# A change to a kernel

A Trainium2 kernel in Tile. Each change is traced through the code before it is run; then its result is given, and at the end why.

## The inputs

From the reference program:

~~~python
kernel_name = 'mk_cond_resid_d1_seqx_r2_324d77'
_drawn_inputs = setup_inputs
def setup_inputs(seed: int=0):
    np.random.seed(seed)
    _w = jnp.asarray
    def _rec_inputs():
        import jax
        import jax.numpy as jnp
        _rk = jax.random.key(seed)
        x = 7.22e-05 + 1 * jax.random.normal(jax.random.fold_in(_rk, 1), (16, 512, 1024), jnp.float32)
        _lenS = 512 - jax.random.randint(jax.random.fold_in(_rk, 7), (16,), 0, max(1, 512 // 4) + 1, jnp.int32)
        _lenS2 = 512 - jax.random.randint(jax.random.fold_in(_rk, 8), (16,), 0, max(1, 512 // 4) + 1, jnp.int32)
        cond_2048 = jax.random.bernoulli(jax.random.fold_in(_rk, 11), 0.5063, (16, 1024)).astype(jnp.float32)
        return (x, cond_2048)
    x, cond_2048 = _rec_inputs()
    def _L0_cond_setup():
        import jax, jax.numpy as jnp
        import numpy as np
        NH = 8
        NEG = -1e+30
        key = jax.random.key(seed)
        k1, k2, k3, k4 = jax.random.split(key, 4)
        B, D, T = (4, 512, 1024)
        x = jax.random.normal(k1, (B, D, T), dtype=jnp.float32)
        mask = jax.random.randint(k2, (B, T), 0, 2).astype(jnp.float32)
        lim = float(np.sqrt(6.0 / (D + D)))
        Wq = jax.random.uniform(k3, (D, D), dtype=jnp.float32, minval=-lim, maxval=lim)
        Wo = jax.random.uniform(k4, (D, D), dtype=jnp.float32, minval=-lim, maxval=lim)
        return {'x': x, 'mask': mask, 'Wq': Wq, 'Wo': Wo}
    _L0_cond_all = _L0_cond_setup()
    _L0_cond_in = {k: v for k, v in _L0_cond_all.items() if k in ('Wq', 'Wo')}
    del _L0_cond_all
    return {'x': x, 'cond_2048': cond_2048, 'L0_cond_Wq': _L0_cond_in['Wq'], 'L0_cond_Wo': _L0_cond_in['Wo']}
def setup_inputs(seed=0):
    import zlib
    import numpy as np
    out = dict(_drawn_inputs(seed))
    spreads = {}
    factors = {}
    for name, (base, spread) in spreads.items():
        noise = np.random.default_rng([zlib.crc32(name.encode()), seed]).standard_normal(out[name].shape)
        drawn = base * np.exp(spread * noise) if base else spread * noise
        out[name] = jnp.asarray(drawn.astype(out[name].dtype))
    for name, factor in factors.items():
        out[name] = (out[name] * factor).astype(out[name].dtype)
    return out
~~~

## The kernel

This version passes the check below. Parts that the changes do not touch are left out, as marked.

~~~python
from contextlib import ExitStack, contextmanager
import numpy as np
import concourse.bacc as bacc
import concourse.bass as bass
import concourse.tile as tile
from concourse import mybir
from concourse.bass_utils import run_bass_kernel_spmd
from concourse.masks import make_identity
F32 = mybir.dt.float32
F32R = mybir.dt.float32r
F16 = mybir.dt.float16
I32 = mybir.dt.int32
AF = mybir.ActivationFunctionType
ALU = mybir.AluOpType
AX = mybir.AxisListType
PS = bass.MemoryType.PSUM
P = 128
D = 512
T = 1024
H = 8
DK = 64
NP = H // 2
DC = D // P
TB = T // P
SCALE = 0.125
NEG = -1.0e30
C = 544
CT = C - 512
CX = 560
HG = H // 2
NB = TB + 1
NMIN = 384
MMAX = 18.0
LIFT = 15 * float(np.log(2.0))
MMIN = 2.0 ** -13
SX = 256.0
SW = 4096.0
XMAX = 32768.0
WMAX = 16384.0
HPO = 300
RATE = 0.75
MOST = 1.3
class Fast:
    def __init__(self, ctx, tc, x, x_nat, mask_t, wq_t, wo_t, out):
# ... lines 45 to 49 left out
        pool = lambda name, bufs, **k: ctx.enter_context(tc.tile_pool(name=name, bufs=bufs, **k))
# ... lines 51 to 55 left out
        self.S = self.ps_s.tile([P, 5 * 512], F32, tag="s", name="pss")
        self.st = {}
# ... lines 58 to 66 left out
    def sb(self, shape, dt, tag, bufs=1):
        return self.one.tile(shape, dt, tag=tag, bufs=bufs, name=tag)
    def pm(self, shape):
        return self.ps_m.tile(shape, F32, tag="m", name="pm")
    def then(self, i):
        if self.last_pe is not None:
            self.tc.add_manual_dep(i.ins, self.last_pe.name,
                                   mybir.DependencyInfo(mybir.DependencyClass.NoSync, mybir.DependencyReason.DATA),
                                   reason="products keep the order of the text")
        self.last_pe = self.pe = i.ins
        return i
    def mm(self, out, lhsT, rhs, start=True, stop=True):
        return self.then(self.nc.tensor.matmul(out, lhsT=lhsT, rhs=rhs, start=start, stop=stop))
    def tr(self, out, x, ident):
        return self.then(self.nc.tensor.transpose(out, x, ident))
    def setup(self, mask_t):
        nc, const = self.nc, self.const
        B = self.B
        fixed = self.fixed = lambda name, shape, dt=F32: const.tile(shape, dt, name=name)
# ... lines 86 to 93 left out
        def iota(name, shape, pattern, base=0, mult=0, dt=F32):
            t = fixed(name, shape, dt)
            nc.gpsimd.iota(t, pattern=pattern, base=base, channel_multiplier=mult,
                           allow_small_or_imprecise_dtypes=True)
            return t
# ... lines 99 to 155 left out
    def load(self, name, c, half=None, after=None):
        if name not in self.w:
            self.w[name] = tuple(self.fixed("w" + name + k, [P, DC, D], F16) for k in "hl")
        cols = slice(0, D) if half is None else slice(half * D // 2, (half + 1) * D // 2)
        raw = self.sb([P, D], F32, "xa", 16)[:, cols]
        self.once(self.nc.sync.dma_start(out=raw, in_=self.src[name][c * P:(c + 1) * P, cols]), after)
        self.raw[name, c, half] = raw, cols
    def split(self, name, c, half=None):
        self.drip(("s", name), 0.65, lambda: self.split_now(name, c, half))
    def split_now(self, name, c, half):
        nc = self.nc
        raw, cols = self.raw[name, c, half]
        hi, lo = (w[:, c, cols] for w in self.w[name])
        with self.behind(*self.exp):
            nc.scalar.activation(hi, raw, AF.Copy, scale=SW)
        nc.vector.scalar_tensor_tensor(lo, raw, SW, hi, ALU.mult, ALU.subtract)
# ... lines 172 to 193 left out
    def permute(self):
        nc, B = self.nc, self.B - 2
        at, mh = self.at16, self.later16
        each = self.sb([P, B, TB, B], F16, "ch")
        self.once(nc.vector.tensor_tensor(each, at.unsqueeze(2).broadcast_to([P, B, TB, B]),
                                mh.rearrange("p b j -> p j b").unsqueeze(1).broadcast_to([P, B, TB, B]), ALU.mult), self.beat)
        with nc.allow_low_precision(reason="one of the terms is 0 or 1, the others are 0"):
            nc.vector.tensor_reduce(self.later16, each, AX.X, ALU.add)
    def active(self, b0, b1):
        nc = self.nc
        if b0:
            mh = self.later16[:, b0 - 2:b1 - 2]
            self.act = mh, mh
            return
        B = b1 - b0
        mb = self.sb([P, B, TB], F32, "sc", 3)
        nc.vector.tensor_scalar(mb, self.mt[:, b0:b1], 0.5, None, ALU.is_gt)
        mh = self.sb([P, B, TB], F16, "mh")
        nc.vector.tensor_copy(mh, mb)
        self.act = mb, mh
    def slots(self, b0, b1):
        nc = self.nc
        B = b1 - b0
        NC = B * TB
# ... lines 218 to 254 left out
    def facts(self, b0, b1):
        self.facts_sums(b0, b1)
        self.facts_end(b0, b1)
    def facts_sums(self, b0, b1):
        nc = self.nc
        B = b1 - b0
# ... lines 261 to 275 left out
    def facts_end(self, b0, b1):
        nc = self.nc
        B = b1 - b0
        ok = self.ok[:, b0:b1]
        t = self.sb([P, B], F32, "sc", 3)
        pe = self.pm([P, B])
        self.mm(pe, lhsT=self.on16, rhs=self.whole_masks, start=True, stop=True)
        with self.hurry():
            nc.vector.tensor_scalar(t, pe, float(T), None, ALU.is_equal)
        nc.vector.tensor_tensor(ok, ok, t, ALU.mult)
    def hot(self, b):
        nc = self.nc
        self.drip(("h", b), 1.2, lambda: self.hot_now(b))
    def hot_now(self, b):
        nc = self.nc
        ol = self.st[b]["ol"] = self.sb([P, TB, P], F16, "tmp", 2)
        lo = self.lo[:, b]
        nc.vector.tensor_tensor(ol, self.io128.unsqueeze(1).broadcast_to([P, TB, P]),
                                lo.unsqueeze(2).broadcast_to([P, TB, P]), ALU.is_equal)
    def index(self, b):
# ... lines 296 to 305 left out
        with self.behind(i):
            group = self.group[b]
            if b == group[-1] and self.kept[b] > 512:
                s["tails"] = self.sb([P, 1], I32, "tails", 3)
                for k, o in enumerate(group):
                    nc.vector.tensor_copy(s["tails"][k * CT:(k + 1) * CT], self.st[o]["idx"][:CT, 4:5])
            A = s["A"] = self.wide[b]
# ... lines 313 to 318 left out
    def behind(self, *ins):
        with ExitStack() as st:
            for i in ins:
                st.enter_context(self.tc.issue_after(i))
            yield
    def once(self, dma, after):
        if after is not None:
            self.tc.add_manual_dep(dma.ins, after.name,
                                   mybir.DependencyInfo(mybir.DependencyClass.Sync, mybir.DependencyReason.DATA),
                                   reason="other transfers come first")
    def warm(self, n):
        t = self.pm([P, P])
        for _ in range(n):
            self.mm(t, lhsT=self.on16, rhs=self.on16)
    def post(self, transfer, before=None, urgent=True):
        if self.paced:
            (self.urgent if urgent else self.spare).append([before, transfer])
        else:
            if before:
                before()
            transfer()
    def drip(self, key, cost, f):
        if self.paced:
            self.line.append((key, cost, f))
        else:
            f()
    def need(self, key):
        last = max((k for k, x in enumerate(self.line) if x[0] == key), default=-1)
        for _ in range(last + 1):
            self.credit -= self.line[0][1]
            self.line.pop(0)[2]()
    def after(self, t):
        self.credit = min(self.credit + RATE * t, MOST)
        while self.line and self.line[0][1] <= self.credit:
            self.credit -= self.line[0][1]
            self.line.pop(0)[2]()
    def issue(self):
        line = self.urgent or self.spare
        if line:
            before, transfer = line.pop(0)
            if before:
                before()
            transfer()
        if self.spare and self.spare[0][0]:
            self.spare[0][0]()
            self.spare[0][0] = None
    def rows(self, idx, tile):
        n = idx.shape[0]
        with self.behind(*self.pool):
            dma = self.nc.gpsimd.indirect_dma_start(out=tile[:n], out_offset=None, in_=self.x,
                                                    in_offset=bass.IndirectOffsetOnAxis(ap=idx, axis=0))
        self.once(dma, self.beat)
        self.pool = [dma.ins]
        return tile
    def gather(self, b, j):
        self.post(lambda: self.gather_now(b, j))
    def gather_now(self, b, j):
        s = self.st[b]
        if j < 4:
            s["xa"].append(self.rows(s["idx"][:, j:j + 1], self.sb([P, D], F32, "xa", 16)))
        else:
            s["xt"] = self.rows(s["idx"][:s["A"] - 512, 4:5], self.sb([P, D], F32, "xt"))
    def start(self, b):
        s = self.st[b] = {"xa": [], "hl": [], "v": [], "c": [], "xm": [], "ps": {}, "edge": {}, "parts": []}
        s["ms2"] = self.sb([P, 2 * DC], F32, "ms2", 2)
    def load_half(self, b, k, after=None):
        c, h = k // 2, k % 2
        t = self.sb([P, T // 2], F32, *((("xm", 2), ("ub", 3), ("xi", 8), ("xi", 8))[k // 2 if b < 2 else 0]))
        self.once(self.nc.sync.dma_start(out=t, in_=self.x_nat[b, c * P:(c + 1) * P, h * T // 2:(h + 1) * T // 2]), after)
        self.st[b]["xm"].append(t)
    def sum_half(self, b, k):
        self.drip(("x", b), 0.7, lambda: self.sum_now(b, k))
    def sum_now(self, b, k):
        s = self.st[b]
        with self.behind(*self.exp):
            self.nc.scalar.activation(s["xm"][k], s["xm"][k], AF.Copy, accum_out=s["ms2"][:, k:k + 1])
    def load_all(self, b, c, after=None):
        if c == 0:
            self.st[b]["row"] = self.nc.values_load(self.first_row[0:1, b - 2:b - 1], engines=[mybir.EngineType.SP], min_val=0,
                                                    max_val=self.B - 1, skip_runtime_bounds_check_because="a rank's batch is one of all")
        t = self.sb([P, T], F32, "xm", 2)
        src = self.x_nat[bass.ds(self.st[b]["row"], 1), c * P:(c + 1) * P, :].rearrange("o p t -> (o p) t")
        self.once(self.nc.sync.dma_start(out=t, in_=src), after)
        self.st[b]["xm"].append(t)
    def hurry(self):
        return self.tc.high_priority(offset=HPO)
    def xsplit(self, dst, src, scaled=False):
        nc = self.nc
        with self.hurry():
            if scaled:
                nc.vector.tensor_copy(self.xh[dst], src)
                nc.vector.tensor_tensor(self.xl[dst], src, self.xh[dst], ALU.subtract)
            else:
                nc.scalar.activation(self.xh[dst], src, AF.Copy, scale=SX)
                self.last_xs = nc.vector.scalar_tensor_tensor(self.xl[dst], src, SX, self.xh[dst], ALU.mult, ALU.subtract).ins
    def range_x(self, b, c):
        self.drip(("r", b), 0.65, lambda: self.range_now(b, c))
    def range_now(self, b, c):
        nc, s = self.nc, self.st[b]
        if c == 0:
            s["top4"] = self.sb([P, DC], F32, "top4", 2)
        self.once(nc.vector.tensor_reduce(s["top4"][:, c:c + 1], self.xh[:, c, :s["A"] + 1], AX.X, ALU.max, apply_absolute_value=True),
                  self.beat)
        if c == DC - 1:
            nc.vector.tensor_reduce(self.big[:, b:b + 1], s["top4"], AX.X, ALU.max)
    def range_w(self, name, c):
        self.drip(("w", name), 0.65, lambda: self.range_w_now(name, c))
    def range_w_now(self, name, c):
        k = self.B + DC * "qo".index(name) + c
        self.once(self.nc.vector.tensor_reduce(self.big[:, k:k + 1], self.w[name][0][:, c, :], AX.X, ALU.max, apply_absolute_value=True),
                  self.beat)
    def ranges(self):
        nc, B = self.nc, self.B
        ok = self.sb([P, B + 2 * DC], F16, "okr")
        nc.vector.tensor_scalar(ok[:, :B], self.big[:, :B], XMAX, None, ALU.is_le)
        nc.vector.tensor_scalar(ok[:, B:], self.big[:, B:], WMAX, None, ALU.is_le)
        pe = self.pm([P, B + 2 * DC])
        self.mm(pe, lhsT=self.on16, rhs=ok)
        least = self.sb([P, 1], F32, "okl")
        nc.vector.tensor_reduce(least, pe, AX.X, ALU.min)
        nc.vector.tensor_scalar(least, least, float(P), None, ALU.is_equal)
        nc.vector.tensor_scalar(self.ok, self.ok, least, None, ALU.mult)
    def xt(self, b, k):
        nc, s = self.nc, self.st[b]
        A = s["A"]
# ... lines 444 to 446 left out
        if n:
            x = s["xa"][k] if k < 4 else s["xt"]
            if b == 0:
                if k > 2:
# ... lines 451 to 462 left out
    def turn_x(self, b, k, n, x):
        nc, s = self.nc, self.st[b]
        hs = s["hs"][:n, k:k + 1]
        t = self.sb([P, 2, D], F16, "xs", 2)
        with self.behind(*self.exp):
            nc.scalar.activation(t[:n, 0], x[:n], AF.Copy, scale=hs)
        nc.vector.scalar_tensor_tensor(t[:n, 1], x[:n], hs, t[:n, 0], ALU.mult, ALU.subtract)
        nc.sync.dma_start(out=self.X[:, :, k * P:k * P + n], in_=t[:n].rearrange("p k d -> p (k d)"), transpose=True)
    def mean_x(self, b):
        nc, s = self.nc, self.st[b]
        A = s["A"]
        if b and A < self.wide[b - 1]:
            nc.gpsimd.memset(self.X[:, :, A + 1:A + 2], 0.0)
        ms = self.sb([P, DC], F32, "ms", 2)
        m = s["ms2"].rearrange("p (c h) -> p c h", h=2)
        if b < 2:
            with self.behind(s["at"]):
                nc.vector.tensor_tensor(ms, m[:, :, 0], m[:, :, 1], ALU.add)
        nc.vector.tensor_scalar(ms, ms if b < 2 else s["ms2"][:, :DC], SX / T, None, ALU.mult)
        self.xsplit((slice(None), slice(None), A), ms, True)
    def query(self, b, e, g):
        nc, s = self.nc, self.st[b]
        A = s["A"]
        if e == 0 and g == 0:
            self.need(("x", b))
        if g == 0:
            s["hl"].append(self.sb([P, 2, CX], F16, "hl", 6))
            if e == 0:
                s["mq"] = self.sb([P, DC], F32, "mq", 3)
# ... lines 492 to 508 left out
    def value(self, b, e):
# ... lines 510 to 520 left out
        else:
            t = self.sb([P, 2, 4, P], F16, "v16", 2)
            for k in range(2):
                nc.sync.dma_start(out=t[:, k], in_=hl[:, k, :512], transpose=True)
            s["parts"].append(t)
            s["v"].append(v)
            return
        s["v"].append(v)
        self.squares(b, e)
    def value_sum(self, b, e):
        s = self.st[b]
        def add():
            self.once(self.nc.vector.tensor_tensor(s["v"][e], s["parts"][e][:, 0], s["parts"][e][:, 1], ALU.add), self.beat)
        def square():
            with self.behind(*self.exp):
                self.squares(b, e)
        self.drip(("v", b, e), 0.65, add)
        self.drip(("v", b, e), 0.65, square)
    def squares(self, b, e):
        nc, s = self.nc, self.st[b]
        v = s["v"][e]
        sq = self.sb([P, 4 * P], F32, "tmp", 2)
        nc.scalar.activation(sq, v.rearrange("p k d -> p (k d)"), AF.Square)
        nc.vector.tensor_reduce(s["sd"][:, e, :], sq.rearrange("p (k d) -> p k d", d=DK), AX.X, ALU.add)
    def tails(self, b, es):
        nc, s = self.nc, self.st[b]
        A, n = s["A"], s["nt"]
        if not n:
            return
        if "tk" not in s:
            s["tk"] = self.sb([P, NP * 4 * CT], F16, "tk", 2)[:, :NP * 4 * n].rearrange("p (e t n) -> p e t n", e=NP, t=2)
            s["vt"] = self.sb([P, NP, P], F16, "vt", 2)
            s["sdt"] = self.sb([P, NP, 2], F32, "sdt", 2)
            s["hitt"] = self.sb([P, 1], F32, "hitt", 3)
            nc.vector.tensor_tensor(s["hitt"], self.tokt[n], self.n[:, b:b + 1], ALU.is_lt)
        for e in es:
            self.drip(("t", b), 0.6, lambda e=e: self.tail(b, e))
    def tail(self, b, e):
        nc, s = self.nc, self.st[b]
        A, n = s["A"], s["nt"]
        edge = s["edge"][e] = self.sb([P, 4, 2 * (C - 512)], F16, "edge", 6)[:, :, :2 * n].rearrange("p (h t) n -> p h t n", h=2)
        for h, at in enumerate((A - 2 * n, 0)):
            nc.vector.tensor_scalar(edge[:, h], s["hl"][e][:, :, at:at + 2 * n], self.half[:, h:h + 1], None, ALU.mult)
        nc.vector.tensor_tensor(s["tk"][:, e].rearrange("p t (h n) -> p t h n", h=2),
                                s["hl"][e][:, :, 512:512 + n].unsqueeze(2).broadcast_to([P, 2, 2, n]),
                                self.half.unsqueeze(1).unsqueeze(3).broadcast_to([P, 2, 2, n]), ALU.mult)
    def tail_value(self, b, es):
        nc, s = self.nc, self.st[b]
        n = s["nt"]
        if not n:
            return
        self.need(("t", b))
        pv = self.pm([P, len(es), P])
        for k, e in enumerate(es):
            for u in range(CT // n):
                self.mm(pv[u * 4 * n:(u + 1) * 4 * n, k, :], lhsT=s["tk"][:, e].rearrange("p t n -> p (t n)"), rhs=self.id16)
        g = slice(es[0], es[-1] + 1)
        nc.scalar.copy(s["vt"][:, g], pv)
        sq = self.sb([P, NP, P], F32, "tmp", 2)[:, :len(es)]
        nc.vector.tensor_tensor(sq, s["vt"][:, g], s["vt"][:, g], ALU.mult)
        t = self.sb([P, NP], F32, "sdu", 2)[:, :len(es)]
        nc.vector.tensor_reduce(t, sq, AX.X, ALU.add)
        nc.vector.tensor_tensor(s["sdt"][:, g], t.unsqueeze(2).broadcast_to([P, len(es), 2]),
                                self.hm[n].unsqueeze(1).broadcast_to([P, len(es), 2]), ALU.mult)
    def peaks(self, b, es):
        nc, s = self.nc, self.st[b]
        for e in es:
            self.need(("v", b, e))
        g = slice(es[0], es[-1] + 1)
        sm = self.smcol[:, 2 * es[0]:2 * es[-1] + 2].rearrange("p (e h) -> p e h", h=2)
        nc.vector.tensor_reduce(sm, s["sd"][:, g, :].rearrange("p e (k h) -> p e h k", h=2), AX.X, ALU.max)
        if s["nt"]:
            nc.vector.tensor_tensor(sm, sm, s["sdt"][:, g], ALU.max)
    def top(self, b, es):
        nc, s = self.nc, self.st[b]
        pt = self.pm([P, P])
        self.tr(pt, self.smcol, self.ident)
        m = s["m"] = self.sb([P, 1], F32, "m", 2)
        with self.hurry():
            nc.vector.tensor_reduce(m, pt, AX.X, ALU.max)
    def bottom(self, b, es):
        nc, s = self.nc, self.st[b]
        hs = slice(2 * es[0], 2 * es[-1] + 2)
        w = hs.stop - hs.start
        pb = self.pm([P, H])
        self.mm(pb, lhsT=s["m"].broadcast_to([P, P]), rhs=self.ident[:, :H])
        if "nm" not in s:
            s["nm"] = self.sb([P, H + 2], F32, "nm", 3)
            s["corr"] = self.sb([P, H + 2], F32, "corr", 3)
        nm = s["nm"]
        with self.hurry():
            s["top"] = nc.vector.tensor_scalar(nm[:, hs], pb[:, hs], -SCALE, LIFT, ALU.mult, ALU.add).ins
        last, nt = hs.stop == H, s["nt"]
        if last and nt:
# ... lines 615 to 624 left out
        if last:
            corr = s["corr"][:, :H + (0 if not nt else j)]
            nc.scalar.activation(corr, nm[:, :H + (0 if not nt else j)], AF.Exp)
            nc.vector.tensor_scalar(corr, corr, self.npad[:, b:b + 1], None, ALU.mult)
    def pieces(self, off, A):
        cut = -(-off // 512) * 512
        if cut == off:
            cut += 512
        return [(0, min(A, cut - off))] + ([(cut - off, A)] if cut - off < A else [])
    def sums(self, b):
        s = self.st[b]
        if "z" not in s:
            s["z"] = self.sb([P, H, 4], F32, "z", 2)
            s["zt"] = self.sb([P, 2], F32, "zt", 2)
    def scores(self, b, p, half):
        nc, s = self.nc, self.st[b]
        A = s["A"]
        self.sums(b)
        hl = s["hl"][p]
        n = 2 * s["nt"]
        start = {(0, 0): 0, (1, 0): A, (0, 1): 2560 - 2 * A, (1, 1): 2560 - A} if n else {(k, h): (2 * h + k) * A for k in range(2) for h in range(2)}
        rows = slice(0, DK), slice(DK, P)
        terms = (0, 0), (0, 1), (1, 0)
        block = lambda k: slice((2 * half + k) * P, (2 * half + k + 1) * P)
        for h in range(2 if n else 0):
            o = 1024 if h == 0 else 1536 - n
            for m, (t, u) in enumerate(terms):
                self.mm(self.S[:, o:o + n], lhsT=hl[:, t, block(1 - h)], rhs=s["edge"][p][:, h, u, :], start=(m == 0), stop=(m == 2))
        first = [(0, 0, 512), (1, 0, 512 - n // 2)] + ([(0, 512, A)] if n else [])
        for k, x, y in first:
            for m, (t, u) in enumerate(terms):
                for h, (j, lo, hi) in enumerate(((k, x, y), (1 - k, A - y, A - x))):
                    o = start[j, h]
                    self.beat = self.mm(self.S[:, o + lo:o + hi], lhsT=hl[rows[h], t, block(j)], rhs=hl[rows[h], u, lo:hi],
                                        start=(m == 0), stop=(m == 2)).ins
        self.exp = []
        for k in range(2):
            for h in range(2):
                i = 2 * half + k
                t = self.sb([P, C], F32, "p", 12)[:, :A]
                o = start[k, h]
                self.exp = [nc.scalar.activation(t, self.S[:, o:o + A], AF.Exp, bias=s["nm"][:, 2 * p + h:2 * p + h + 1], scale=SCALE,
                                                 accum_out=s["z"][:, 2 * p + h, i:i + 1]).ins]
                s["ps"][p, i, h] = t
        self.after(1.7)
    def tail_scores(self, b):
        nc, s = self.nc, self.st[b]
        A, n = s["A"], s["nt"]
        if not n:
            return
        self.sums(b)
        w = 2 * n
        per = P // w
        s["pt"] = self.sb([P, NP, C], F16, "pt")
        if per == 2:
            s["pu"] = self.sb([DK, NP, C], F16, "pu")
        for j in range(NP // per):
            o = 1024 * j + 512 - A // 2
            for x, y in self.pieces(o, A):
                for m, (t, u) in enumerate(((0, 0), (0, 1), (1, 0))):
                    for r in range(per):
                        e = j * per + r
                        self.beat = self.mm(self.S[r * w:(r + 1) * w, o + x:o + y], lhsT=s["tk"][:, e, t, :], rhs=s["hl"][e][:, u, x:y],
                                            start=(m == 0), stop=(m == 2)).ins
        for j in range(NP // per):
            o = 1024 * j + 512 - A // 2
            t = self.sb([P, C], F32, "p", 12)[:, :A]
# ... lines 692 to 703 left out
    def attend(self, b, p):
        nc, s = self.nc, self.st[b]
        A, nt = s["A"], s["nt"]
        CH = A // 2
        self.need(("v", b, p))
        c = self.sb([P, C], F32, "c", 5)
        for g in range(2):
            cols = slice(g * CH, (g + 1) * CH)
            po = self.pm([P, CH])
            for i in range(4):
                for k in range(2):
                    self.mm(po[k * DK:(k + 1) * DK], lhsT=s["v"][p][:, i, k * DK:(k + 1) * DK], rhs=s["ps"][p, i, k][:, cols],
                            start=(i == 0), stop=(i == 3 and not nt))
            if nt:
                n = min(6 * nt, P)
# ... lines 719 to 723 left out
            self.after(2.0)
        s["c"].append(c)
    def recip_sums(self, b, es):
        nc, s = self.nc, self.st[b]
        nt, corr = s["nt"], s["corr"]
        lo, hi = 2 * es[0], 2 * es[-1] + 2
        r = self.rcol[:, 4 * lo:4 * hi]
        m = r.rearrange("p (h k) -> p h k", k=4)
        with self.hurry():
            nc.vector.tensor_tensor(m, s["z"][:, lo:hi, :], corr[:, lo:hi].unsqueeze(2).broadcast_to([P, hi - lo, 4]), ALU.subtract)
            j = 0
            if nt and hi == H:
                j = 2 if nt == CT else 1
                nc.vector.tensor_tensor(self.rcol[:, 32:32 + j], s["zt"][:, :j], corr[:, H:H + j], ALU.subtract)
            q = self.rcol[:, 4 * lo:4 * hi + j]
            nc.vector.tensor_scalar(q, q, 1e-35, 1.0 / SX, ALU.max, ALU.mult)
            nc.vector.reciprocal(q, q)
            nc.vector.tensor_tensor(m, m, self.hit[:, b, :4].unsqueeze(1).broadcast_to([P, hi - lo, 4]), ALU.mult)
            if j:
                t = self.rcol[:, 32:32 + j]
                nc.vector.tensor_tensor(t, t, s["hitt"].broadcast_to([P, j]), ALU.mult)
    def recip_rows(self, b, es):
# ... lines 746 to 752 left out
        rd = self.dram.tile([34, P], F32, tag="rd", name="rd")
        nc.sync.dma_start(out=rd, in_=rr)
        if es[0] == 0:
            s["rb"] = self.sb([P, NP, C], F32, "rb")
        rb = s["rb"]
        g = slice(es[0], es[-1] + 1)
# ... lines 759 to 762 left out
        for k in range(2 if nt else 0):
            rows = slice(k * DK, (k + 1) * DK)
            src = rd[32:34, :].rearrange("j t -> (j t)")[:H * nt].rearrange("(p k t) -> k p t", k=2, t=nt)[k:k + 1, g]
            nc.sync.dma_start(out=rb[rows, g, 512:A], in_=src.broadcast_to([DK, len(es), nt]))
    def norm(self, b, p):
        nc, s = self.nc, self.st[b]
        group = self.group[b]
        k = b - group[0]
        o = k * CT
        if p == 0:
            s["ch"] = self.sb([P, NP, 512], F16, "ch")
            s["cl"] = self.sb([P, NP, 512], F16, "cl")
            if self.kept[b] > 512:
                if k == 0:
                    s["ct"] = self.sb([P, NP, P], F16, "cth"), self.sb([P, NP, P], F16, "ctl")
                else:
                    s["ct"] = self.st[b - 1]["ct"]
# ... lines 780 to 785 left out
    def norm_scale(self, b, p):
        nc, s = self.nc, self.st[b]
        A = s["A"]
        c = s["c"][p]
        if A < self.kept[b]:
            nc.vector.tensor_copy(c[:, A:], s["mq"][:, p:p + 1].broadcast_to([P, C - A]))
        self.once(nc.vector.tensor_tensor(c[:, :A], c[:, :A], s["rb"][:, p, :A], ALU.mult), self.beat)
        nc.vector.scalar_tensor_tensor(c[:, NMIN:A], s["nh"], s["mq"][:, p:p + 1], c[:, NMIN:A], ALU.mult, ALU.add)
    def norm_split(self, b, p, o):
        nc, s = self.nc, self.st[b]
        c = s["c"][p]
        ch, cl = s["ch"][:, p, :], s["cl"][:, p, :]
        self.once(nc.vector.tensor_copy(ch, c[:, :512]), self.beat)
        nc.vector.tensor_tensor(cl, c[:, :512], ch, ALU.subtract)
        if self.kept[b] > 512:
            th, tl = (t[:, p, o:o + CT] for t in s["ct"])
            nc.vector.tensor_copy(th, c[:, 512:])
            nc.vector.tensor_tensor(tl, c[:, 512:], th, ALU.subtract)
    def product(self, ch, cl, cols, po=None, es=range(DC)):
        if po is None:
            po = self.pm([P, D])
        self.need(("s", "o"))
        wh, wl = self.w["o"]
        for e in es:
            for k, (a, w) in enumerate(((ch, wh), (ch, wl), (cl, wh))):
                self.beat = self.mm(po[:cols.stop - cols.start], lhsT=a[:, e, cols], rhs=w[:, e, :],
                                    start=(e == 0 and k == 0), stop=(e == DC - 1 and k == 2)).ins
        return po
    def plus(self, x, po):
        self.nc.vector.scalar_tensor_tensor(x, po, 1.0 / (SX * SW), x, ALU.mult, ALU.add)
    def project(self, b, i, *part):
        s = self.st[b]
        for p in range(NP):
            self.need(("n", b, p))
        po = self.product(s["ch"], s["cl"], slice(i * P, (i + 1) * P), *part)
        x = s["xa"][i]
        with self.hurry():
            self.plus(x, po)
        self.after(2.6)
        self.scatter(s["idx"][:, i:i + 1], x)
    def late(self, b, j, tag="xi", bufs=8):
        self.post(lambda: self.late_now(b, j, *(("xg", 1) if j == 4 else (tag, bufs))), urgent=j == 4)
    def late_now(self, b, j, tag, bufs):
        s = self.st[b]
        idx = s["tails"][:len(self.group[b]) * CT] if j == 4 else s["idx"][:P if j < 8 else T - self.kept[b] - 3 * P, j:j + 1]
        s.setdefault("xi", {})[j] = self.rows(idx, self.sb([P, D], F32, tag, bufs)), idx
    def project_tail(self, b, *part):
        nc, s = self.nc, self.st[b]
        for p in range(NP):
            self.need(("n", b, p))
        group = self.group[b]
# ... lines 837 to 846 left out
    def project_means(self, b):
        nc = self.nc
        group = self.group[b]
        n = len(group)
        m = self.sb([P, 2, NP, n], F16, "um")
        for k, o in enumerate(group):
            mq = self.st[o]["mq"]
            nc.vector.tensor_copy(m[:, 0, :, k], mq)
# ... lines 855 to 859 left out
    def spread(self, group, rows):
        nc = self.nc
        ud = self.dram.tile([len(group), D], F32, tag="ud", name="ud")
        for k, row in enumerate(rows):
            nc.sync.dma_start(out=ud[k:k + 1, :], in_=row)
        for k, o in enumerate(group):
            ub = self.st[o]["ub"] = self.sb([P, D], F32, "ub", 3)
            nc.sync.dma_start(out=ub, in_=ud[k:k + 1, :].broadcast_to([P, D]))
    def rest(self, b, j):
        s = self.st[b]
        def add():
            x, idx = s["xi"][j]
            n = idx.shape[0]
            self.once(self.nc.vector.tensor_tensor(x[:n], x[:n], s["ub"][:n], ALU.add), self.beat)
        def leave():
            x, idx = s["xi"][j]
            self.scatter_now(idx, x[:idx.shape[0]])
        self.post(leave, add, False)
    def scatter(self, idx, x):
        self.post(lambda: self.scatter_now(idx, x))
    def scatter_now(self, idx, x):
        with self.behind(*(() if self.pool and self.pool[0] in self.scatters else self.pool)):
            dma = self.nc.gpsimd.indirect_dma_start(out=self.out, out_offset=bass.IndirectOffsetOnAxis(ap=idx, axis=0),
                                                    in_=x, in_offset=None)
        self.once(dma, self.beat)
        i = dma.ins
        self.tc.declare_no_dep(i, group="scatter", reason="the slots of all batches are different rows")
        self.tc.add_to_no_dep_group("scatter", i)
        self.scatters.append(i)
        self.pool = [i]
    def last(self, b):
        s = self.st[b]
        for p in range(3):
            self.need(("n", b, p))
        self.recip_sums(b, [3])
        self.attend(b, 3)
        self.recip_rows(b, [3])
        while self.urgent or self.spare:
            self.issue()
        self.paced = False
        pos = [self.S[:, i * 512:(i + 1) * 512] for i in range(4)]
        for i in range(4):
            self.product(s["ch"], s["cl"], slice(i * P, (i + 1) * P), pos[i], range(3))
        self.norm(b, 3)
        for i in range(4):
            self.project(b, i, pos[i], range(3, DC))
    def run(self, flag):
        B = self.B
        ALL, LOW, HIGH = [0, 1, 2, 3], [0, 1], [2, 3]
        self.group = {}
        ends = list(range(B - 3, -1, -3))[::-1] + [B - 1]
        tails, rests = {}, {}
        for i, e in enumerate(ends):
            g = list(range(ends[i - 1] + 1 if i else 0, e + 1))
            for k, b in enumerate(g):
                self.group[b] = g
                rests.setdefault(min(e + 1 + (k if e < B - 3 else k // 2), B - 1), []).append(b)
            tails[e + 1] = e
        groups = [(2, 4), (4, 8), (8, 11), (11, B - 2), (B - 2, B)]
        for b in range(2):
            self.start(b)
# ... lines 921 to 924 left out
        self.warm(36)
        self.hot(0)
        self.index(0)
        for j in range(5):
# ... lines 929 to 931 left out
        for k in range(2 * DC):
            self.sum_half(0, k)
        with self.behind(self.st[0]["at"]):
            for c in range(DC):
                self.split("q", c, 0)
            with self.hurry():
                self.order()
            self.setup2()
        self.warm(60)
        for k in range(3):
            self.xt(0, k)
            self.warm(8)
        for c in range(DC):
            self.load("q", c, 1, self.pe)
        self.query(0, 0, 0)
        self.xt(0, 3)
        self.xt(0, 4)
        self.facts(0, 2)
        self.query(0, 1, 0)
        self.query(0, 0, 1)
        with self.behind(self.last_xs):
            self.hot(1)
            self.index(1)
        self.query(0, 1, 1)
        self.value(0, 0)
        for j in range(4 if self.wide[1] == 512 else 5):
            self.gather(1, j)
        for c in range(DC):
            self.split("q", c, 1)
        for k in range(2 * DC):
            self.load_half(1, k, self.last_xt)
        self.query(0, 2, 0)
        self.value(0, 1)
        self.tails(0, LOW)
        self.tail_value(0, LOW)
        self.peaks(0, LOW)
        self.query(0, 2, 1)
        self.top(0, LOW)
        self.query(0, 3, 0)
        self.bottom(0, LOW)
        first_top = self.st[0]["top"]
        for c in range(DC):
            self.range_x(0, c)
        self.value(0, 2)
        self.query(0, 3, 1)
        self.value(0, 3)
        self.tails(0, HIGH)
        self.tail_value(0, HIGH)
        for c in range(DC):
            self.load("o", c, None, first_top)
        self.paced = True
        L = lambda f, *a: lambda: f(*a)
        Q = lambda n, e, g: L(self.query, n, e, g)
        for b in range(B + 1):
            o, n, a = b - 1, b + 1, b + 2
            if b == B:
                self.last(o)
                break
            fill = [[] for _ in range(8)]
            if b:
                fill[0] += [L(self.recip_rows, o, ALL), L(self.attend, o, 3)]
                fill[1] += [L(self.norm, o, 0)]
                fill[2] += [L(self.norm, o, 1)]
                fill[3] += [L(self.norm, o, 2)]
                fill[4] += [L(self.norm, o, 3)]
            else:
                fill[0] += [L(self.peaks, 0, HIGH), L(self.top, 0, HIGH), L(self.xt, 1, 0), L(self.xt, 1, 1)]
                fill[1] += [L(self.bottom, 0, HIGH), L(self.tail_scores, 0), L(self.xt, 1, 2), L(self.xt, 1, 3)]
                for k in range(2 * DC):
                    fill[k // 3].append(L(self.sum_half, 1, k))
                fill[2] += [L(self.xt, 1, 4)]
                for c in range(DC):
                    fill[c + 4].append(L(self.split, "o", c))
                    fill[c + 2].append(L(self.range_w, "q", c))
            for g in groups:
                if b == g[0] - 2:
                    if not b:
                        fill[2] += [L(self.permute)]
                    fill[0 if b else 3] += [L(self.active, *g), L(self.slots, *g)]
                if b == g[0] - 1:
                    fill[1] += [L(self.facts_sums, *g)]
                    fill[3] += [L(self.facts_end, *g)]
            if b:
                fill[0] += [L(self.tail_scores, b)]
            for p in range(3):
                fill[2 * p + 2].insert(0, L(self.attend, b, p))
            late = []
            if n < B:
                if b in tails:
                    fill[0] += [L(self.late, o, 4)]
                    fill[5] += [L(self.project_tail, o)]
                for x in rests.get(b, []):
                    fill[0] += [L(self.late, x, j) for j in range(5, 9)]
                    late += [L(self.rest, x, j) for j in range(5, 9)]
                V = lambda e: L(self.value, n, e)
                W = lambda e: L(self.value_sum, n, e)
                if b:
                    fill[0] += [Q(n, 0, 0)]
                    fill[1] += [Q(n, 0, 1), V(0), Q(n, 1, 0), Q(n, 1, 1), V(1)]
                    fill[2] += [W(0)]
                    fill[3] += [W(1), Q(n, 2, 0), Q(n, 2, 1), V(2), Q(n, 3, 0)]
                    fill[4] += [Q(n, 3, 1), V(3), W(2)]
                    fill[5] += [W(3)]
                else:
                    fill[3] += [Q(n, 0, 0), Q(n, 0, 1), V(0), Q(n, 1, 0), Q(n, 1, 1), V(1)]
                    fill[4] += [W(0), Q(n, 2, 0)]
                    fill[5] += [W(1), Q(n, 2, 1), V(2), Q(n, 3, 0), Q(n, 3, 1), V(3)]
                    fill[6] += [W(2), W(3)]
                for c in range(DC):
                    fill[4 + (c // 2 if b else 2)].append(L(self.range_x, n, c))
                fill[5] += [L(self.tails, n, ALL), L(self.tail_value, n, ALL)]
                fill[6] += [L(self.peaks, n, ALL), L(self.top, n, ALL)]
                fill[7].insert(0, L(self.bottom, n, ALL))
            if a < B:
                self.start(a)
                for c in range(DC):
                    fill[2 * c // 2].append(L(self.load_all, a, c, None if b else first_top))
                    fill[c + 2 if b else 4 + c // 2].append(L(self.sum_half, a, c))
                fill[0 if b else 4] += [L(self.hot, a)]
                fill[1 if b else 5] += [L(self.index, a)] + [L(self.gather, a, j) for j in range(5 if self.wide[a] > 512 else 4)]
                fill[6] += [L(self.xt, a, 0), L(self.xt, a, 1)]
                fill[7] += [L(self.xt, a, k) for k in (2, 3, 4)]
            if b == 1:
                for c in range(DC):
                    fill[c].append(L(self.range_w, "o", c))
            if b:
                P_ = [L(self.project, o, i) for i in range(4)]
                fill[5] = P_[:2] + fill[5]
                fill[7] = [P_[2]] + fill[7][:1] + [P_[3]] + fill[7][1:]
            fill[5] += late
            if b == B - 1:
                fill[0] += [L(self.project_means, b)]
                fill[7] += [self.ranges]
                places = [("xi", 8), ("xa", 16)]
                come = [[L(self.late, x, j, *places[k % 2]) for j in range(5, 9)] for k, x in enumerate(rests[b])]
                leave = [[L(self.rest, x, j) for j in range(5, 9)] for x in rests[b]]
                fill[0] += come[0]
                for k, (c, l) in enumerate(zip(come[1:] + [[]], leave)):
                    fill[3 + k] += c + l
                fill[6] = [fill[6][0], L(self.recip_sums, b, [0, 1, 2]), L(self.recip_rows, b, [0, 1, 2])] + fill[6][1:]
                fill[7] = fill[7][:1] + [L(self.norm, b, 0), L(self.norm, b, 1)] + fill[7][1:] + [L(self.norm, b, 2)]
            if b:
                self.recip_sums(o, ALL)
            for st in range(8):
                self.scores(b, st // 2, st % 2)
                self.issue()
                for f in fill[st]:
                    f()
                    self.issue()
            self.st.pop(b - 4, None)
        bad = self.const.tile([1, 1], F32, name="bad")
        self.nc.vector.tensor_reduce(bad, self.ok[0:1, :], AX.X, ALU.add)
        self.nc.vector.tensor_scalar(flag, bad, -1.0, float(B), ALU.mult, ALU.add)
def general_batch(tc, pools, consts, b, x, mask, out):
    nc = tc.nc
    big, wrk, small, ps_s, ps_t, ps_o = pools
    ident, wq, wo = consts
    bs = bass.ds(b, 1)
    xt = big.tile([P, TB, D], F32, name="g_xt")
    nc.sync.dma_start(out=xt, in_=x[bs].rearrange("o (j p) d -> p (o j) d", p=P))
    cm = big.tile([P, T], F32, name="g_cm")
    nc.scalar.dma_start(out=cm, in_=mask[bs].broadcast_to([P, T]))
    rm = small.tile([P, TB], F32, name="g_rm")
    with nc.allow_non_contiguous_dma(reason="mask by token"):
        nc.scalar.dma_start(out=rm, in_=mask[bs].rearrange("o (j p) -> p (o j)", p=P))
    neg = big.tile([P, T], F32, name="g_neg")
    nc.vector.tensor_scalar(neg, cm, -1.0, -NEG, ALU.add, ALU.mult)
    xT = big.tile([P, DC, T], F32, name="g_xT")
    for c in range(DC):
        for g in range(2):
            pt = ps_t.tile([P, 4, P], F32, name="g_pt")
            for k in range(4):
                nc.tensor.transpose(pt[:, k, :], xt[:, 4 * g + k, c * P:(c + 1) * P], ident)
            nc.vector.tensor_copy(xT[:, c, g * 512:(g + 1) * 512], pt.rearrange("p k t -> p (k t)"))
    qT = big.tile([P, DC, T], F32, name="g_qT")
    for e in range(DC):
        for g in range(2):
            pq = ps_o.tile([P, 512], F32, name="g_po")
            for c in range(DC):
                nc.tensor.matmul(pq, lhsT=wq[:, c, e * P:(e + 1) * P], rhs=xT[:, c, g * 512:(g + 1) * 512],
                                 start=(c == 0), stop=(c == DC - 1))
            nc.scalar.copy(qT[:, e, g * 512:(g + 1) * 512], pq)
    v = big.tile([P, TB, D], F32, name="g_v")
    for j in range(TB):
        pt = ps_t.tile([P, 4, P], F32, name="g_pt")
        for e in range(DC):
            nc.tensor.transpose(pt[:, e, :], qT[:, e, j * P:(j + 1) * P], ident)
        nc.vector.tensor_copy(v[:, j, :], pt.rearrange("p k t -> p (k t)"))
    for i in range(TB):
        ctx = wrk.tile([P, D], F32, name="g_ctx")
        for h in range(H):
            r0, e = (h % 2) * DK, h // 2
            ps = ps_s.tile([P, T], F32, name="g_ps")
# ... lines 1125 to 1127 left out
            lg = wrk.tile([P, T], F32, name="g_lg")
# ... lines 1129 to 1131 left out
            mx = small.tile([P, 1], F32, name="g_mx")
            nc.vector.tensor_reduce(mx, lg, AX.X, ALU.max)
            nmx = small.tile([P, 1], F32, name="g_nmx")
            nc.vector.tensor_scalar(nmx, mx, -1.0, None, ALU.mult)
            z = small.tile([P, 1], F32, name="g_z")
            p = wrk.tile([P, T], F32, name="g_p")
            nc.scalar.activation(p, lg, AF.Exp, bias=nmx, scale=1.0, accum_out=z)
            rz = small.tile([P, 1], F32, name="g_rz")
            nc.vector.reciprocal(rz, z)
            pT = wrk.tile([P, TB, P], F32, name="g_pT")
            for g in range(2):
                pt = ps_t.tile([P, 4, P], F32, name="g_pt")
# ... lines 1144 to 1146 left out
            pc = ps_o.tile([P, DK], F32, name="g_pc")
# ... lines 1148 to 1151 left out
        cT = wrk.tile([P, 4, P], F32, name="g_cT")
        pt = ps_t.tile([P, 4, P], F32, name="g_pt")
# ... lines 1154 to 1156 left out
        po = ps_o.tile([P, 512], F32, name="g_po")
        for e in range(DC):
            nc.tensor.matmul(po, lhsT=cT[:, e, :], rhs=wo[:, e, :], start=(e == 0), stop=(e == DC - 1))
        ot = wrk.tile([P, D], F32, name="g_ot")
        nc.vector.tensor_tensor(ot, po, xt[:, i, :], ALU.add)
        nc.sync.dma_start(out=out[bs, i * P:(i + 1) * P, :].rearrange("o p d -> (o p) d"), in_=ot)
def general(tc, x, mask, wq_t, wo_t, out, B):
# ... lines 1164 to 1166 left out
    with ExitStack() as c:
        pool = lambda name, bufs, **k: c.enter_context(tc.tile_pool(name=name, bufs=bufs, **k))
# ... lines 1169 to 1171 left out
        ident = k.tile([P, P], F32, name="g_ident")
        make_identity(nc, ident)
        wq = k.tile([P, DC, D], F32, name="g_wq")
        nc.sync.dma_start(out=wq, in_=wq_t.rearrange("(c p) e -> p c e", p=P))
        wo = k.tile([P, DC, D], F32, name="g_wo")
# ... lines 1177 to 1179 left out
def attention_kernel(tc, x, x_nat, mask_t, mask, wq_t, wo_t, out):
    nc = tc.nc
    B = x.shape[0] // T
    with tc.tile_pool(name="flag", bufs=1) as fp:
        flag = fp.tile([1, 1], I32, name="flag")
# ... lines 1185 to 1188 left out
        with tc.If(bad > 0):
            first = nc.vector.memset(flag, 0)
            for i in fast.scatters:
                tc.add_manual_dep(first.ins, i.name, mybir.DependencyInfo(mybir.DependencyClass.Sync, mybir.DependencyReason.DATA),
                                  reason="the rows are written again")
            general(tc, x, mask, wq_t, wo_t, out, B)
def arrays_of(x, cond_2048, L0_cond_Wq, L0_cond_Wo):
    B = x.shape[0]
    return {
        "x_in": np.ascontiguousarray(np.transpose(x, (0, 2, 1))).reshape(B * T, D),
        "x_nat_in": np.ascontiguousarray(x),
        "mask_t_in": np.ascontiguousarray(np.transpose(cond_2048.reshape(B, TB, P), (2, 0, 1))),
        "mask_in": np.ascontiguousarray(cond_2048),
        "wq_in": np.ascontiguousarray(np.transpose(L0_cond_Wq)),
        "wo_in": np.ascontiguousarray(np.transpose(L0_cond_Wo)),
    }
def kernel(x, cond_2048, L0_cond_Wq, L0_cond_Wo):
    nc = bacc.Bacc("TRN2", target_bir_lowering=False, num_devices=1, dynamic_dma_scratch_size=4096)
    arrays = arrays_of(x, cond_2048, L0_cond_Wq, L0_cond_Wo)
    aps = [nc.dram_tensor(n, a.shape, mybir.dt.from_np(a.dtype), kind="ExternalInput").ap() for n, a in arrays.items()]
    out = nc.dram_tensor("y_out", arrays["x_in"].shape, F32, kind="ExternalOutput").ap()
    with tile.TileContext(nc) as tc:
        attention_kernel(tc, *aps, out)
    r = run_bass_kernel_spmd(nc, [arrays], core_ids=[0])
    B, d, t = x.shape
    return np.ascontiguousarray(np.transpose(r.results[0]["y_out"].reshape(B, t, d), (0, 2, 1)))
~~~

## The check

Each version is built for the chip and then run in the instruction-level simulator with its race detector on. The run must end, and the outputs must be finite and agree with the reference within bounds. A version can fail by a data race, a semaphore race, a deadlock, NaN or inf, wrong values, a read of memory that it has not written, or a refusal by the build. The simulator fills memory that was never written with NaN and refuses most reads of bytes that still belong to an earlier tile. Tile gives a tile its slot at its first write; tiles of one tag take their slots in the order in which the code first writes them, while other ready work may be reordered; a deadlock over slots is found when the kernel is built. The race detector takes semaphore waits and drains, with what follows from them, as order. Queue order serves between TensorE's matmuls and transposes, except in the row-tile case below; on another engine it does not order a compute instruction's write after an earlier compute instruction's read, whatever the distance. It also counts as data races, when nothing orders them, two engines on one PSUM bank and 32-partition quadrant, reads included; two matmuls from different row tiles of one tiling mode into one bank and quadrant; and two Pool instructions in which different Q7 cores both read or both write the same 16 partitions, the cores being counted from each operand's start partition. A wait on an engine's compute instruction covers its earlier compute instructions. Most reads of SBUF or PSUM bytes last written under another tensor's name are refused, padding included.

## Change 1, to the kernel above

~~~diff
--- before.py
+++ after.py
@@ -988,21 +988,22 @@
                 self.last(o)
                 break
             fill = [[] for _ in range(8)]
+            side = [[] for _ in range(8)]
             if b:
                 fill[0] += [L(self.recip_rows, o, ALL), L(self.attend, o, 3)]
-                fill[1] += [L(self.norm, o, 0)]
-                fill[2] += [L(self.norm, o, 1)]
-                fill[3] += [L(self.norm, o, 2)]
-                fill[4] += [L(self.norm, o, 3)]
+                for p in range(NP):
+                    side[p + 1].append(L(self.norm, o, p))
             else:
-                fill[0] += [L(self.peaks, 0, HIGH), L(self.top, 0, HIGH), L(self.xt, 1, 0), L(self.xt, 1, 1)]
-                fill[1] += [L(self.bottom, 0, HIGH), L(self.tail_scores, 0), L(self.xt, 1, 2), L(self.xt, 1, 3)]
+                fill[0] += [L(self.peaks, 0, HIGH), L(self.top, 0, HIGH)]
+                fill[1] += [L(self.bottom, 0, HIGH), L(self.tail_scores, 0)]
+                for k in range(4):
+                    side[k // 2].append(L(self.xt, 1, k))
                 for k in range(2 * DC):
-                    fill[k // 3].append(L(self.sum_half, 1, k))
-                fill[2] += [L(self.xt, 1, 4)]
+                    side[k // 3].append(L(self.sum_half, 1, k))
+                side[2] += [L(self.xt, 1, 4)]
                 for c in range(DC):
-                    fill[c + 4].append(L(self.split, "o", c))
-                    fill[c + 2].append(L(self.range_w, "q", c))
+                    side[c + 4].append(L(self.split, "o", c))
+                    side[c + 2].append(L(self.range_w, "q", c))
             for g in groups:
                 if b == g[0] - 2:
                     if not b:
@@ -1028,32 +1029,36 @@
                 if b:
                     fill[0] += [Q(n, 0, 0)]
                     fill[1] += [Q(n, 0, 1), V(0), Q(n, 1, 0), Q(n, 1, 1), V(1)]
-                    fill[2] += [W(0)]
-                    fill[3] += [W(1), Q(n, 2, 0), Q(n, 2, 1), V(2), Q(n, 3, 0)]
-                    fill[4] += [Q(n, 3, 1), V(3), W(2)]
-                    fill[5] += [W(3)]
+                    fill[3] += [Q(n, 2, 0), Q(n, 2, 1), V(2), Q(n, 3, 0)]
+                    fill[4] += [Q(n, 3, 1), V(3)]
+                    for st, e in ((2, 0), (3, 1), (4, 2), (5, 3)):
+                        side[st].append(W(e))
+                    for c in range(DC):
+                        side[c // 2].append(L(self.range_x, n, c))
                 else:
                     fill[3] += [Q(n, 0, 0), Q(n, 0, 1), V(0), Q(n, 1, 0), Q(n, 1, 1), V(1)]
-                    fill[4] += [W(0), Q(n, 2, 0)]
-                    fill[5] += [W(1), Q(n, 2, 1), V(2), Q(n, 3, 0), Q(n, 3, 1), V(3)]
-                    fill[6] += [W(2), W(3)]
-                for c in range(DC):
-                    fill[4 + (c // 2 if b else 2)].append(L(self.range_x, n, c))
-                fill[5] += [L(self.tails, n, ALL), L(self.tail_value, n, ALL)]
+                    fill[4] += [Q(n, 2, 0)]
+                    fill[5] += [Q(n, 2, 1), V(2), Q(n, 3, 0), Q(n, 3, 1), V(3)]
+                    for st, e in ((4, 0), (5, 1), (6, 2), (6, 3)):
+                        side[st].append(W(e))
+                    for c in range(DC):
+                        side[3 + c].append(L(self.range_x, n, c))
+                side[5 if b else 6] += [L(self.tails, n, ALL)]
+                fill[5 if b else 6] += [L(self.tail_value, n, ALL)]
                 fill[6] += [L(self.peaks, n, ALL), L(self.top, n, ALL)]
                 fill[7].insert(0, L(self.bottom, n, ALL))
             if a < B:
                 self.start(a)
                 for c in range(DC):
                     fill[2 * c // 2].append(L(self.load_all, a, c, None if b else first_top))
-                    fill[c + 2 if b else 4 + c // 2].append(L(self.sum_half, a, c))
-                fill[0 if b else 4] += [L(self.hot, a)]
+                    side[c + 2 if b else 4 + c // 2].append(L(self.sum_half, a, c))
+                side[0 if b else 4] += [L(self.hot, a)]
                 fill[1 if b else 5] += [L(self.index, a)] + [L(self.gather, a, j) for j in range(5 if self.wide[a] > 512 else 4)]
-                fill[6] += [L(self.xt, a, 0), L(self.xt, a, 1)]
-                fill[7] += [L(self.xt, a, k) for k in (2, 3, 4)]
+                for k, st in enumerate((5, 6, 6, 7, 7) if b else (6, 6, 7, 7, 7)):
+                    side[st].append(L(self.xt, a, k))
             if b == 1:
                 for c in range(DC):
-                    fill[c].append(L(self.range_w, "o", c))
+                    side[c].append(L(self.range_w, "o", c))
             if b:
                 P_ = [L(self.project, o, i) for i in range(4)]
                 fill[5] = P_[:2] + fill[5]
@@ -1069,12 +1074,14 @@
                 for k, (c, l) in enumerate(zip(come[1:] + [[]], leave)):
                     fill[3 + k] += c + l
                 fill[6] = [fill[6][0], L(self.recip_sums, b, [0, 1, 2]), L(self.recip_rows, b, [0, 1, 2])] + fill[6][1:]
-                fill[7] = fill[7][:1] + [L(self.norm, b, 0), L(self.norm, b, 1)] + fill[7][1:] + [L(self.norm, b, 2)]
+                side[7] += [L(self.norm, b, p) for p in range(3)]
             if b:
                 self.recip_sums(o, ALL)
             for st in range(8):
                 self.scores(b, st // 2, st % 2)
                 self.issue()
+                for f in side[st]:
+                    f()
                 for f in fill[st]:
                     f()
                     self.issue()
~~~

### Trace

1. Hunks in order.
- Hunk 1 adds `side`. It moves `norm(o,p)` to `side[p+1]`, and at b=0 moves `xt(1,k)`, `sum_half(1,k)`, `split("o",c)` and `range_w("q",c)` into `side`. Touched: tile X, tags xs, ch, cl, tiles w and big.
- Hunk 2 moves `value_sum`, `range_x`, `tails`, `sum_half(a,c)`, `hot(a)`, `xt(a,k)` and `range_w("o",c)`. Touched: tags v16, edge, tk, xm, tmp, and reads of `self.xh`, `self.lo`. `range_x` goes from stages 4-5 to 0-1 (b>0) and from 6 to 3..6 (b=0). `xt(a,0)` goes from stage 6 to 5 (b>0). At b=0, `tails` and `tail_value` go from 5 to 6.
- Hunk 3 puts `norm(15,0..2)` in `side[7]`, and runs `side[st]` after `scores` and before `fill[st]`, without `issue()`.

2. Fewer `issue()` calls: do gathers still arrive before `xt`? `gather` posts one urgent entry and stays in `fill`, where each item is followed by `self.issue()`. For b>0 the gathers stand in `fill[1]`, and the first `xt(a,0)` is in `side[5]`. For b=0 they are in `fill[5]`, and `xt(2,0)` is in `side[6]`. Urgent entries go first, so `s["xa"][k]` exists. The spare line carries about 8 entries per b against roughly 40 to 50 calls, and it is FIFO, so `late_now` still precedes its `rest`. Closed by `line = self.urgent or self.spare`.

3. Is X overwritten while batch n's queries still need it? At b>0 the last is `Q(n,3,1)` in `fill[4]`, and `xt(a,0)` is in `side[5]`, emitted later. At b=0 the last is in `fill[5]`, and `xt(2,0)` is in `side[6]`. At b=0 `xt(1,0)` comes after all queries of batch 0 and after `range_x(0,c)`, which ran directly because `paced` was still False. Tile orders the write after those reads.

4. Do the moved consumers find their Python lists filled? `W(0)` in `side[2]` follows `V(0)` in `fill[1]`; `W(2)` in `side[4]` follows `V(2)` in `fill[3]`; `W(3)` in `side[5]` follows `V(3)` in `fill[4]`. At b=0, `W(2)` and `W(3)` in `side[6]` follow `fill[5]`. `sum_half(a,c)` in `side[c+2]` follows `load_all(a,c)` in `fill[c]`; at b=0 stage 4+c//2 follows stage c. `tails` in `side[5]` or `side[6]` follows all four `hl`. All hold.

5. Edge slots, 6 of them: at b>0, stage 5, `scores(b,2,1)` has been emitted, so only edge(b,3) has a reader to come. Four new ones make 5. At b=0 stage 6 has the same count or fewer.

6. Last batch: `norm(15,p)` now enters the line before P2 and P3 of batch 14. Tag ch has one slot. After P2, `after(2.6)` may emit `norm_split(15,0)`, a write of ch(15), while P3 still reads ch(14). Does that cycle? The write waits for P3's matmuls. P3 needs ch(14), weights and a PSUM slot, none of them behind that write. The `beat` it waits on is P2's or an earlier matmul. Vector work may be reordered, so the wait closes without a cycle. The partly omitted `norm` leaves its drip costs unknown.

7. `range_x(n,c)` now enters at stages 0 and 1. Its read reaches column A, the mean column. Whether `mean_x` precedes it depends on omitted lines of `xt` or `query`. A stale column would only alter `big`, and the drawn data lie far below XMAX. `ranges` at b=15 still comes after them: `project` calls `need(("n",14,p))`, which flushes all earlier FIFO entries.

8. `hot(a)` reads `lo = self.lo[:, b]`. When is that column written? For group (4,8), at b=2 the line `fill[0 if b else 3] += [L(self.active, *g), L(self.slots, *g)]` puts `slots(4,8)` in `fill[0]`. The same holds for (8,11) at b=6, (11,14) at b=9 and (14,16) at b=12. At each, a = b+2 = g[0], the group's first batch. Before the change, `hot(a)` was appended to `fill[0]` after `slots`. Now it stands in `side[0]`, queued before any of `fill[0]`. The body of `slots` is partly left out; the per-column indexing, the old order and the b=0 placement (slots in stage 3, hot in stage 4) point to it as the writer of `lo`.

9. Does the queueing in `drip` hide this? `drip` only appends, and emission happens in `after` or `need`. `fill[0]` begins with `recip_rows`, then `attend(o,3)`, and only then `active` and `slots`. `attend` calls `self.after(2.0)` for each g, twice. At b=2 `side[0]` queues `range_x(3,0)` at 0.65, `range_x(3,1)` at 0.65, then `hot(4)` at 1.2. With the line empty and no debt beforehand, the first `after` raises the credit to the cap 1.3, and both ranges go, leaving 0. The second adds 1.5, capped to 1.3, and 1.2 <= 1.3, so `hot_now(4)` is emitted inside `attend`, before `slots(4,8)` is called.

10. Is the line empty there? `peaks` in `fill[6]` needs `("v",n,3)`, and `tail_value` needs `("t",n)`, so most entries have left by stage 6. What can remain is `sum_half(a,3)` at 0.7, plus anything `xt` queues in omitted lines. Stage 7 and the next start supply `scores` 1.275, P2 and P3 up to 1.95 each (capped), then `scores(b,0,0)` 1.275. This covers 0.7 and a debt of a few units. If `xt` drips, or forced `need` calls leave a large debt, `hot` may stay queued until `index(a)`, past `slots`. There are four occasions, b=2, 6, 9 and 12, and one is enough.

11. What happens then? Tile derives dependencies from the order in which instructions are traced. The `tensor_tensor` in `hot_now(4)` is traced before the write of column 4 of `lo`, so no read-after-write edge exists; the later write becomes a write after the read. Column 4 has no earlier visible writer, since `slots` for (2,4) covers columns 2 and 3. The bytes are unwritten: the read is of NaN fill. Were the tile preset in omitted setup lines, the one-hot rows would instead be wrong and the values would suffer.

12. The other moves stand. `range_w("o",c)` queued at b=1 comes after `split("o",c)` from b=0 in the FIFO. `hot(2)` in `side[4]` at b=0 follows `slots(2,4)` in `fill[3]`, and `hot(a)` for a group's later batches follows an earlier b's slots.

13. Weighing: the leading fault is `hot(g[0])` queued ahead of `slots`, which the credit arithmetic lets run inside `attend(o,3)`. It is fixed by trace order, not by timing, once the credit suffices. The doubt lies in the unseen drip costs and a possible preset of `lo`. The forecast is a read of unwritten memory, with wrong values as the next possibility.

Verdict before the run: it reads memory that it has not written, or goes out of bounds (chance of passing: 24 in 100).

### Result

The version read memory that it had not written, or went out of bounds.

~~~text
RuntimeError: Attempt to read data for sbuf tensor lo_99 (id: 18) accessed memory that's uninitialized
~~~

## Trying a fix

Steps 8 to 11 found this fault: the message names `lo`, which `hot_now` reads as `self.lo[:, b]` when `hot(a)` in `side[0]` runs ahead of `slots` in `fill[0]`. The same slip is likely in `range_x(n, c)`: from `side[0]` it can precede `Q(n, 0, 0)`, whose left-out lines probably write mean column A.

~~~diff
--- before.py
+++ after.py
@@ -1035,5 +1035,5 @@
                         side[st].append(W(e))
                     for c in range(DC):
-                        side[c // 2].append(L(self.range_x, n, c))
+                        side[2 + c // 2].append(L(self.range_x, n, c))
                 else:
                     fill[3] += [Q(n, 0, 0), Q(n, 0, 1), V(0), Q(n, 1, 0), Q(n, 1, 1), V(1)]
@@ -1053,5 +1053,5 @@
                     fill[2 * c // 2].append(L(self.load_all, a, c, None if b else first_top))
                     side[c + 2 if b else 4 + c // 2].append(L(self.sum_half, a, c))
-                side[0 if b else 4] += [L(self.hot, a)]
+                (fill[0] if b else side[4]).append(L(self.hot, a))
                 fill[1 if b else 5] += [L(self.index, a)] + [L(self.gather, a, j) for j in range(5 if self.wide[a] > 512 else 4)]
                 for k, st in enumerate((5, 6, 6, 7, 7) if b else (6, 6, 7, 7, 7)):
~~~

`hot(a)` now enters the line only after `slots` of its group has been traced, and still before `index(a)` in `fill[1]`. `range_x` enters at stages 2 and 3, after both queries of e = 0 and ahead of `xt(a, 0)`. Remaining risks are the unseen drip costs, a later flush of the range entries, which delays other entries, and a race from the earlier norms of batch 15 that the first fault hid. Chance of passing: 77 in 100.

The patched version passed the check.

The run confirms that `hot` after `slots` ends the read of unwritten `lo`; the patched version was not run on a chip. This cures the fault but gives up the side placement of `hot` for every b > 0, though only the first batch of a group needs it. The `range_x` hunk guesses at left-out lines and is unproven alone. At b=0, `side[3 + c]` still queues `range_x(1, 0)` before `Q(1, 0, 0)`.

## Why change 1 failed

The deciding rule is Tile's: trace order gives a read its dependency on a write, and the check refuses unwritten bytes. In the base, `fill[0 if b else 4] += [L(self.hot, a)]` was appended after `active` and `slots`, and that protected the read. A chip (not run) would compare `io128` with whatever bytes lie there, so the one-hot tile could be wrong.

The trace in hindsight. Steps 8 and 9 decided it.

Step 2 is false in its counts. "about 8 entries" per b: `rests` gives 16 at b=14 and 24 at b=15. "roughly 40 to 50 calls": b=2 alone has 55 or 56, 8 after `scores` and 47 or 48 in `fill`. Its conclusion does not depend on them.

Steps 8 and 11 rested on the unprinted body of `slots`; step 10 left open debts from the omitted part of `xt`. The result settles that some `lo` read came before its write, and that no setup line preset those bytes. The other moves, those of `norm` and `tails` among them, remain in the patched version, which ran clean in the simulator; only `range_x` for b > 0 is queued two stages later there. The doubt of step 7 about the mean column stays open.

To carry over. When work is moved into a list that runs before another list in the same stage, check for each moved reader whether its producer stays in the later list, at the iterations where both fall together (here the first batch of each group from (4,8) on), and whether a deferred queue can emit it before the producer is called.
